# A change to a kernel

A Trainium2 kernel in raw Bass. Each change is traced through the code before it is run; then its result is given, and at the end why.

## The inputs

From the reference program:

~~~python
kernel_name = 'mk_prb_d1_jaxref_r8_17d16a'
~~~

The reference program's inputs, by name, type and shape:

~~~text
L0_attn_hidden_states: float32 [2, 2048, 256]
L0_attn_slope_rate: float32 [16, 1, 1]
L0_attn_w_qkv: float32 [6144, 256]
L0_attn_w_gate: float32 [2048, 256]
L0_attn_w_out: float32 [256, 2048]
L0_attn_norm_w: float32 [2048]
L0_ffn_router_w: float32 [256, 64]
L0_ffn_router_bias: float32 [64]
L0_ffn_wg: float32 [64, 256, 64]
L0_ffn_wu: float32 [64, 256, 64]
L0_ffn_wd: float32 [64, 64, 256]
L0_ffn_swg: float32 [2, 256, 256]
L0_ffn_swu: float32 [2, 256, 256]
L0_ffn_swd: float32 [2, 256, 256]
~~~

## The kernel

This version passes the check below. Parts that the changes do not touch are left out, as marked.

~~~python
from contextlib import ExitStack
import concourse.bass as bass
from concourse import mybir
F32 = mybir.dt.float32
F32R = mybir.dt.float32r
BF16 = mybir.dt.bfloat16
I32 = mybir.dt.int32
U32 = mybir.dt.uint32
ALU = mybir.AluOpType
ACT = mybir.ActivationFunctionType
AX = mybir.AxisListType
P = 128
B, N, D = 2, 2048, 256
T = B * N
KD = D // P
NH, HD = 16, 128
SB = 512
NSB = T // SB
CH = SB // P
SB_PER_SEQ = N // SB
NT = T // P
E, F, TOPK = 64, 64, 4
SLOT_TILES = T * TOPK // P + E
S, HS = 2, 256
FT = S * HS // P
LN_EPS = 1e-5
RMS_EPS = 1e-6
NSTEP = NH * NSB
SW = 2 * KD * 512 + FT * D
PLAIN, GATHER = 2, 8
ZERO_PARTS = NSB - 2
RING = 3
NPAIR = SLOT_TILES // 2
assert NPAIR == 2 * (GATHER - PLAIN) * NSB and NT == CH * (NH - GATHER)
WE = KD * 2 * F + P
GU = ((4, 5), (0, 1))
LINKS = 9
WC = KD * 4 * P
TAB = 2 * P + 2
def lightning_moe(nc, x, slope, wqkv, wgate, wout, norm_w, router_w, router_bias,
                  wexp, swg, swu, swd, out):
    xn_dram = nc.dram_tensor("xn_rows", [T, D], F32, kind="Internal").ap()
    slot_x = nc.dram_tensor("slot_x", [SLOT_TILES * P, D], F32, kind="Internal").ap()
    slot_y = nc.dram_tensor("slot_y", [SLOT_TILES * P, D], F32, kind="Internal").ap()
    tab_dram = nc.dram_tensor("decay_tables", [NH, P, TAB], F32, kind="Internal").ap()
    part = nc.dram_tensor("part", [T, D], F32, kind="Internal").ap()
    part2 = nc.dram_tensor("part2", [T, D], F32, kind="Internal").ap()
    top = ExitStack()
    with top:
        def sem(name):
            return top.enter_context(nc.semaphore(name))
        def sb_in(stack):
            return lambda name, shape, dt=F32: stack.enter_context(nc.sbuf_tensor(name, shape, dt))
        bank = [top.enter_context(nc.psum_tensor(f"bank{i}", [P, 512], F32)) for i in range(8)]
# ... lines 55 to 145 left out
        def head_weights(i):
            return keep(f"wh{i}", [P, WC + D], F32R), keep(f"wl{i}", [P, WC + D], F32R)
# ... lines 148 to 159 left out
        state = keep("state", [P, CH, HD])
        o2 = keep("o2", [P, SB])
        og = keep("og", [P, SB])
        ogh = keep("ogh", [P, SB], F32R)
# ... lines 164 to 167 left out
        hc1 = keep("hc1", [P, TAB])
        acc = keep("acc", [P, KD, T])
        ssq = keep("ssq", [P, T])
        w1 = head_weights(1)
        wh, wl, hc = (w0[0], w1[0]), (w0[1], w1[1]), (hc0, hc1)
# ... lines 173 to 179 left out
        x_loaded = [sem(f"x_loaded{u}") for u in range(RING)]
        slots_zero = sem("slots_zero")
        stats_done = sem("stats_done")
        aggr_done = sem("aggr_done")
        var_ready = sem("var_ready")
        rstd_ready = sem("rstd_ready")
        xn_ready = sem("xn_ready")
        xn_stored = sem("xn_stored")
        xT_mm = sem("xT_mm")
        xf_ready = sem("xf_ready")
# ... lines 190 to 194 left out
        pr_ready = sem("pr_ready")
        tab_stored = sem("tab_stored")
        slope_loaded = sem("slope_loaded")
        counted = sem("counted")
# ... lines 199 to 207 left out
        ecl_ready = sem("ecl_ready")
        routed = sem("routed")
        swh_ready = sem("swh_ready")
        swl_ready = sem("swl_ready")
# ... lines 212 to 217 left out
        part_ready = sem("part_ready")
        part_stored = sem("part_stored")
        raw_loaded = sem("raw_loaded")
        wos_ready = sem("wos_ready")
        wh_ready = sem("wh_ready")
        w_ready = sem("w_ready")
        zeroed = sem("zeroed")
        k_mm = sem("k_mm")
        v_mm = sem("v_mm")
# ... lines 227 to 246 left out
        state_zero = sem("state_zero")
        acc_added = sem("acc_added")
        og_ready = sem("og_ready")
        ssq_added = sem("ssq_added")
        row_loaded = [sem(f"row_loaded{r}") for r in range(CH)]
        idx_copied = sem("idx_copied")
        scattered = [sem(f"scattered{r}") for r in range(CH)]
        pair_loaded = [sem(f"pair_loaded{r}") for r in range(2)]
        xsT_mm = sem("xsT_mm")
# ... lines 256 to 287 left out
        slot_y_pair = slot_y.rearrange("(t c p) d -> t p c d", c=2, p=P)
        zero_parts = slot_x.rearrange("(q p n r) d -> q p n (r d)", q=ZERO_PARTS, p=P, r=2)
        def at(ap, i):
            rest = " ".join("abc"[1:len(ap.shape) - 1])
            return ap[bass.ds(i, 1)].rearrange(f"o a {rest} -> (o a) {rest}")
        def at_col(tensor, i):
            return tensor[:, bass.ds(i, 1), :].rearrange("p o n -> p (o n)")
        def chunks(ap):
            return ap.rearrange("p (c m) -> p c m", c=CH)
        def per_chunk(ap):
            return ap.unsqueeze(1).to_broadcast([P, CH, ap.shape[-1]])
        def halves(tensor):
            return tensor[:].rearrange("p (c d) -> p c d", c=2)
        def heads(eng, first_pair, last_pair, head):
            with eng.Fori(first_pair, last_pair) as hp:
                for par in range(2):
                    head(2 * hp + par, par)
        block = top.enter_context(nc.Block())
        @block.sync
        def _(sp):
            sp.dma_start(slope_b[:], slope.partition_broadcast(P)).then_inc(slope_loaded, 16)
            sp.dma_start(xin[0][:], x_grp[0]).then_inc(x_loaded[0], 16)
            for dst, src in ((rw[:], router_w.rearrange("(k p) e -> p k e", p=P)),
                             (rbias[:], router_bias.partition_broadcast(P))):
                sp.dma_start(dst, src).then_inc(consts_loaded, 16)
            w = sraw[:, 0:2 * KD * 512].rearrange("p (i k s h) -> p i k s h", i=2, k=KD, s=S)
            for i, src in enumerate((swg, swu)):
                for s in range(S):
                    sp.dma_start(w[:, i, :, s, :], src[s].rearrange("(k p) h -> p k h", p=P)).then_inc(sraw_loaded, 16)
            sp.dma_start(sraw[:, 2 * KD * 512:].rearrange("p (t d) -> p t d", d=D),
                         swd.rearrange("s (t p) d -> p (s t) d", p=P)).then_inc(sdown_loaded, 16)
            for u in range(1, RING):
                sp.dma_start(xin[u][:], x_grp[u]).then_inc(x_loaded[u], 16)
            def store_rows(g):
                sp.wait_ge(xn_ready, CH * (g + 1))
                sp.dma_start(xn_grp[g], xn[:]).then_inc(xn_stored, 16)
            def group(g):
                if g < NSB - 1:
                    store_rows(g + 1)
                sp.wait_ge(part_ready, CH * (g + 1))
                if g < NSB - RING:
                    sp.dma_start(xin[g % RING][:], x_grp[g + RING]).then_inc(x_loaded[g % RING], 16)
                sp.dma_start(part_grp[g], res4[:]).then_inc(part_stored, 16)
                if g < ZERO_PARTS:
                    sp.dma_start(zero_parts[g], zeros[:].unsqueeze(1).to_broadcast([P, SLOT_TILES // 2 // ZERO_PARTS, 2 * D])).then_inc(slots_zero, 16)
            sp.wait_ge(dve_const, 3)
            sp.wait_ge(tab_ready, 3)
            sp.dma_start(tab_dram.rearrange("h p n -> p h n"), tab[:]).then_inc(tab_stored, 16)
            store_rows(0)
            for g in range(NSB - 2):
                group(g)
            def load_head(h):
                w = raw[:, 0:WC].rearrange("p (k n) -> p k n", k=KD)
                sp.dma_start(w[:, :, 0:3 * HD], at(wqkv, h)).then_inc(raw_loaded, 16)
                sp.dma_start(w[:, :, 3 * HD:4 * HD], at(wgate, h)).then_inc(raw_loaded, 16)
                sp.dma_start(raw[:, WC:WC + D], at(wout, h)).then_inc(raw_loaded, 16)
                sp.dma_start(raw[:, WC + D:WC + D + 1], at(norm_w, h)).then_inc(raw_loaded, 16)
                sp.dma_start(raw[:, WC + D + 1:], at(tab_dram, h)).then_inc(raw_loaded, 16)
            def next_head(h):
                sp.wait_ge(w_ready, h + 1)
                load_head((h + 1) % NH)
            sp.wait_ge(tab_stored, 16)
            load_head(0)
            for g in range(NSB - 2, NSB):
                group(g)
            for h in range(PLAIN):
                next_head(h)
            for r in range(CH):
                sp.wait_ge(scattered[r], 16 * TOPK * NT // CH)
            sp.wait_ge(routed, 1)
            def load_pair(q, r):
                sp.dma_start(xs[r][:], at(slot_x_pair, q)).then_inc(pair_loaded[r], 16)
                for j in range(2):
                    e = sp.value_load(etab[0:1, bass.ds(q * 2 + j, 1)], min_val=0, max_val=E - 1)
                    sp.dma_start(we[r][:, j, :], at(wexp, e)).then_inc(pair_loaded[r], 16)
            def expert_step(m, more):
                for r in range(2):
                    q = 2 * m + r
                    sp.wait_ge(y_mm, q + 1)
                    if more:
                        load_pair(q + 2, r)
                    sp.wait_ge(ys_ready, q + 1)
                    sp.dma_start(at(slot_y_pair, q), ys[r][:]).then_inc(y_stored[r], 16)
            for r in range(2):
                load_pair(r, r)
            def expert_head(h, par):
                next_head(h)
                expert_step((h - PLAIN) * NSB, True)
                with sp.Fori(1, NSB) as b:
                    expert_step((h - PLAIN) * NSB + b, True)
            heads(sp, PLAIN // 2, GATHER // 2 - 1, expert_head)
            expert_head(GATHER - 2, 0)
            m = (GATHER - 1 - PLAIN) * NSB
            next_head(GATHER - 1)
            expert_step(m, True)
            with sp.Fori(1, NSB - 1) as b:
                expert_step(m + b, True)
            expert_step(m + NSB - 1, False)
            for r in range(2):
                sp.wait_ge(y_stored[r], 16 * NPAIR // 2)
            def gather_head(h, par):
                next_head(h)
                t0 = (h - GATHER) * CH
                for c2 in range(2):
                    for r in range(2):
                        sp.wait_ge(part2_stored[r], 16 * ((h - GATHER) * 2 + c2))
                        sp.dma_start(xr[r][:], at(part_tile, t0 + 2 * c2 + r)).then_inc(xr_loaded[r], 16)
                    for r in range(2):
                        sp.wait_ge(summed, TOPK * (t0 + 2 * c2 + r + 1))
                        sp.dma_start(at(part2_tile, t0 + 2 * c2 + r), xr[r][:]).then_inc(part2_stored[r], 16)
            sp.wait_ge(part_stored, 16 * NSB)
            heads(sp, GATHER // 2, NH // 2, gather_head)
            for r in range(2):
                sp.wait_ge(part2_stored[r], 16 * NT // 2)
            for r in range(4):
                sp.dma_start(halves(res[r]), part2_pair[r]).then_inc(res_loaded[r], 16)
            with sp.Fori(0, NT // 8 - 1) as q:
                for r in range(4):
                    sp.wait_ge(final, 8 * q + 2 * (r + 1))
# ... lines 407 to 410 left out
            for r in range(4):
                sp.wait_ge(final, NT - 8 + 2 * (r + 1))
                sp.dma_start(out_pair[NT // 2 - 4 + r], halves(res[r])).then_inc(out_stored[r], 16)
            for r in range(4):
                sp.wait_ge(out_stored[r], 16 * NT // 8)
        @block.gpsimd
        def _(pool):
# ... lines 418 to 431 left out
            def normalise(g):
                pool.wait_ge(var_ready, g + 1)
                pool.tensor_tensor(rs[:], ve[:], mhalf[:], ALU.pow).then_inc(rstd_ready, 1)
                pool.wait_ge(rstd_ready, g + 1)
                pool.wait_ge(xn_stored, 16 * g)
                pool.wait_ge(xT_mm, g)
                pool.nop(nofuse=True)
                for c in range(CH // 2):
                    pool.tensor_scalar(xn[:, c, :], xin[g % RING][:, c, :], mv[:, c, 0:1], rs[:, c:c + 1],
                                       ALU.subtract, ALU.mult).then_inc(xn_ready, 1)
            normalise(0)
            pool.wait_ge(tables, 2 * NH)
            pool.affine_select(out=tab[:, :, 0:P], in_=tab[:, :, 0:P], pattern=[[0, NH], [1, P]], compare_op=ALU.is_ge,
                               fill=0.0, base=0, channel_multiplier=-1).then_inc(tab_ready, 1)
            for g in range(1, NSB):
                normalise(g)
            pool.wait_ge(k_mm, 1)
            pool.wait_ge(ecl_ready, 1)
            pool.wait_ge(pr_ready, 1)
            pool.memset(ogh[:].bitcast(F32), 0.0).then_inc(zeroed, 1)
            pool.memset(ogl[:].bitcast(F32), 0.0).then_inc(zeroed, 1)
            pool.wait_ge(part_stored, 16 * NSB)
            pool.wait_ge(xn_stored, 16 * NSB)
            pool.wait_ge(slots_zero, 16 * ZERO_PARTS)
            pool.wait_ge(tab_stored, 16)
            for k in range(KD):
                pool.memset(acc[:, k, :], 0.0).then_inc(zeroed, 1)
            pool.memset(ssq[:], 0.0).then_inc(zeroed, 1)
            with pool.Fori(0, NT // CH) as q:
                pool.wait_ge(pos_ready, q + 1)
                for r in range(CH):
                    t = q * CH + r
                    pool.wait_ge(scattered[r], 16 * TOPK * q)
                    pool.nop(nofuse=True)
                    pool.tensor_copy(cur_pos[r][:], at_col(pos, t)).then_inc(idx_copied, 1)
                    pool.dma_start(row[:, r, :], at(xn_tile, t)).then_inc(row_loaded[r], 16)
                for r in range(CH):
                    t = q * CH + r
                    pool.wait_ge(idx_copied, t + 1)
                    pool.wait_ge(row_loaded[r], 16 * (q + 1))
                    pool.nop(nofuse=True)
                    for k in range(TOPK):
                        pool.indirect_dma_start(out=slot_x, out_offset=bass.IndirectOffsetOnAxis(cur_pos[r][:, k:k + 1], 0),
                                                in_=row[:, r, :], in_offset=None).then_inc(scattered[r], 16)
            for r in range(2):
                pool.wait_ge(y_stored[r], 16 * NPAIR // 2)
            with pool.Fori(0, NT // 2) as q:
                for r in range(2):
                    t = q * 2 + r
# ... lines 481 to 487 left out
                    for k in range(TOPK):
                        pool.indirect_dma_start(out=yk[r][:, k, :], out_offset=None, in_=slot_y,
                                                in_offset=bass.IndirectOffsetOnAxis(picked[r][:, k:k + 1], 0)).then_inc(gathered[r], 16)
            pool.wait_ge(rmsv_ready, 1)
            pool.tensor_tensor(rms[:], rmsv[:], mhalf2[:], ALU.pow).then_inc(rms_ready, 1)
        @block.scalar
        def _(act):
            def rows_T(g):
                act.wait_ge(xT_mm, g + 1)
                act.wait_ge(shl_ready, FT * g)
                act.nop(nofuse=True)
                for k in range(KD):
                    act.copy(xh[:, k, bass.ds(g * SB, SB)], bank[k][:]).then_inc(xh_ready, 1)
                for k in range(KD):
                    act.copy(xf[:, k, :], bank[k][:]).then_inc(xf_ready, 1)
# ... lines 503 to 512 left out
            def group(g, more):
                def gate(ft):
                    act.wait_ge(sgu_mm, g * FT + ft + 1)
                    if ft == 0:
                        act.wait_ge(logits_mm, g + 1)
                    act.activation(ssg[ft % 2], bank[GU[ft % 2][0]][:], ACT.Silu).then_inc(ssg_ready, 1)
                def high(ft):
                    act.wait_ge(sh_ready, g * FT + ft + 1)
                    if ft == 0:
                        act.wait_ge(down_mm, 2 * g)
                    act.copy(shh[:, ft, :], sh[ft % 2]).then_inc(shh_ready, 1)
                act.activation(warm[:], ones[:], ACT.Silu)
                gate(0)
                high(0)
                gate(1)
                high(1)
                gate(2)
                gate(3)
                high(2)
                high(3)
                if more:
                    rows_T(g + 1)
            with act.Fori(0, NSB - 1) as g:
                group(g, True)
            def split_high_in(h, par):
                act.wait_ge(raw_loaded, 80 * (h + 1))
                act.copy(wh[par][:, 0:WC], raw[:, 0:WC]).then_inc(wh_ready, 1)
            def split_high_out(h, par):
                act.wait_ge(wos_ready, h + 1)
                act.copy(wh[par][:, WC:WC + D], wos[:]).then_inc(wh_ready, 1)
            def step(i, experts, next_weights=()):
                m = 2 * (i - PLAIN * NSB)
                def turned(r):
                    act.wait_ge(xsT_mm, m + r + 1)
                    act.copy(xsT[:].rearrange("p j k m -> p (j k m)"), bank[6][:]).then_inc(xsT_ready, 1)
                def silu_pair(r):
                    act.wait_ge(gu_mm, m + r + 1)
                    g = bank[7][:, 0:4 * F].rearrange("p (j f) -> p j f", j=2)[:, :, 0:F]
                    act.activation(sg[:], g, ACT.Silu).then_inc(sg_ready, 1)
                def result(r):
                    act.wait_ge(y_mm, m + r + 1)
                    act.wait_ge(y_stored[r], 8 * m)
                    for half in range(2):
                        ins = act.copy(ys[r][:, :, half * P:(half + 1) * P], bank[7 - half][:, 0:2 * P].rearrange("p (j m) -> p j m", j=2))
                    ins.then_inc(ys_ready, 1)
                act.wait_ge(k_mm, i + 1)
                act.activation(kT[:], bank[0][:], ACT.Silu).then_inc(k_silu, 1)
                if experts:
                    turned(0)
                act.wait_ge(v_mm, i + 1)
                act.activation(vT[:], bank[1][:], ACT.Silu).then_inc(v_silu, 1)
                if experts:
                    silu_pair(0)
                act.wait_ge(q_mm, i + 1)
                act.activation(qT[:], bank[2][:], ACT.Silu).then_inc(q_silu, 1)
                act.wait_ge(vT_mm, i + 1)
                act.copy(vt[:], bank[4][:]).then_inc(vt_ready, 1)
                if experts:
                    result(0)
                act.wait_ge(g_mm, i + 1)
                act.wait_ge(og_ready, i)
                act.activation(tg[:], bank[0][:], ACT.Tanh, scale=0.5).then_inc(tanh_done, 1)
                if experts:
                    turned(1)
                    silu_pair(1)
                    result(1)
                if next_weights:
                    act.wait_ge(zeroed, 3)
                    split_high_in(*next_weights)
                act.wait_ge(o_mm, i + 1)
                act.wait_ge(ssq_added, i)
                act.activation(o2[:], bank[5][:], ACT.Square).then_inc(o2_ready, 1)
                if next_weights:
                    split_high_out(*next_weights)
                act.wait_ge(og_ready, i + 1)
                act.copy(ogh[:], og[:]).then_inc(ogh_ready, 1)
            split_high_in(0, 0)
            split_high_out(0, 0)
            group(NSB - 1, False)
            act.wait_ge(lc_ready, NSB)
            act.activation(lc[:].rearrange("p t e -> p (t e)"), lc[:].rearrange("p t e -> p (t e)"), ACT.Exp).then_inc(pr_ready, 1)
            def head(experts):
                def run(h, par):
                    step(h * NSB, experts, (h + 1, 1 - par))
                    with act.Fori(1, NSB) as b:
                        step(h * NSB + b, experts)
                return run
            for h in range(PLAIN):
                head(False)(h, h % 2)
            act.wait_ge(wgt_ready, 1)
            heads(act, PLAIN // 2, GATHER // 2, head(True))
            heads(act, GATHER // 2, NH // 2, head(False))
        @block.vector
        def _(dve):
# ... lines 607 to 611 left out
            dve.wait_ge(pool_step, 7)
            dve.tensor_scalar(ns_all[:], slope_b[:], -1.0, None, ALU.mult).then_inc(route, 1)
            dve.tensor_scalar(dm0[:], dm[:], 0.0, None, ALU.max).then_inc(dve_const, 1)
            dve.wait_ge(route, 1)
            dve.tensor_tensor(karg[:], kcol[:], ns_all[:], ALU.mult).then_inc(dve_const, 1)
            NCONST = 1
            def statistics(g, q, u):
# ... lines 619 to 626 left out
                dve.wait_ge(aggr_done, CH * (g + 1))
                dve.tensor_scalar(ve[:], mv[:, :, 1], LN_EPS, None, ALU.add).then_inc(var_ready, 1)
            def rows_low(g):
                dve.wait_ge(xf_ready, KD * (g + 1))
                dve.nop(nofuse=True)
                for k in range(KD):
                    dve.tensor_tensor(xl[:, k, bass.ds(g * SB, SB)], bank[k][:],
                                      xh[:, k, bass.ds(g * SB, SB)].bitcast(F32), ALU.subtract).then_inc(xl_ready, 1)
            def normalise(g, u, first):
                dve.wait_ge(rstd_ready, g + 1)
                dve.wait_ge(xn_stored, 16 * g)
                dve.wait_ge(xT_mm, g)
                dve.nop(nofuse=True)
                for c in range(first, CH):
                    dve.tensor_scalar(xn[:, c, :], xin[u][:, c, :], mv[:, c, 0:1], rs[:, c:c + 1],
                                      ALU.subtract, ALU.mult).then_inc(xn_ready, 1)
# ... lines 643 to 650 left out
            def group(g, q, u, more):
                n = [0]
                def link(ins):
                    n[0] += 1
                    ins.then_inc(route, 1)
                    dve.wait_ge(route, NCONST + g * LINKS + n[0])
                def shared(ft):
                    j = g * FT + ft
                    dve.wait_ge(ssg_ready, j + 1)
                    if ft >= 2:
                        dve.wait_ge(shl_ready, j - 1)
                    dve.tensor_tensor(sh[ft % 2], ssg[ft % 2], bank[GU[ft % 2][1]][:], ALU.mult).then_inc(sh_ready, 1)
                def shared_low(ft):
                    j = g * FT + ft
                    dve.wait_ge(shh_ready, j + 1)
                    dve.tensor_tensor(shl[:, ft, :], sh[ft % 2], shh[:, ft, :].bitcast(F32), ALU.subtract).then_inc(shl_ready, 1)
# ... lines 667 to 669 left out
                dve.tensor_tensor(lc[:, bass.ds(g * CH, CH), :], lg, mx[:].unsqueeze(2).to_broadcast([P, CH, E]), ALU.subtract).then_inc(lc_ready, 1)
                link(dve.tensor_tensor(lgb[:], lg, per_chunk(rbias[:]), ALU.add))
                dve.nop(nofuse=True)
                for c in range(CH):
                    ins = dve.max(m8[:, c, :], lgb[:, c, :])
                    link(ins) if c == CH - 1 else None
                dve.nop(nofuse=True)
                for c in range(CH):
                    ins = dve.max_index(i8[:, c, :], m8[:, c, :], lgb[:, c, :])
                    link(ins) if c == CH - 1 else None
                idx = idxf[:, bass.ds(g * CH * TOPK, CH * TOPK)]
                link(dve.tensor_copy(idx.rearrange("p (c k) -> p c k", c=CH), i8[:, :, 0:TOPK]))
# ... lines 682 to 689 left out
                dve.nop(nofuse=True)
                with nc.allow_low_precision(reason="counts below 256 are exact"):
                    dve.tensor_reduce(mask[:], oh[:].rearrange("p (c k) e -> p c e k", k=TOPK), AX.X, ALU.add).then_inc(mask_ready, 1)
                shared_low(1)
                if more:
# ... lines 695 to 703 left out
                dve.nop(nofuse=True)
                link(dve.tensor_reduce(rank[:, bass.ds(g * CH * TOPK, CH * TOPK)], prod[:], AX.X, ALU.add))
                link(dve.tensor_reduce(mgrp[:], mask[:].rearrange("p c e -> p e c"), AX.X, ALU.add))
                dve.tensor_tensor(macc[:], macc[:], mgrp[:], ALU.add).then_inc(macc_ready, 1)
                assert n[0] == LINKS, n
                if more:
                    rows_low(g + 1)
                dve.wait_ge(part_stored, 16 * g)
                for c in range(CH):
                    dve.wait_ge(down_mm, 2 * g + c // 2 + 1)
                    half = (c % 2) * D
                    dve.tensor_tensor(res4[:, c, :], xin[u][:, c, :], bank[6 + c // 2][:, half:half + D],
                                      ALU.add).then_inc(part_ready, 1)
            def scale_out(h):
                dve.wait_ge(raw_loaded, 80 * (h + 1))
                dve.tensor_scalar(wos[:], raw[:, WC:WC + D], raw[:, WC + D:WC + D + 1], 0.5,
                                  ALU.mult, ALU.mult).then_inc(wos_ready, 1)
            def split_low_in(h, par):
                dve.wait_ge(wh_ready, 2 * (h + 1))
                dve.tensor_tensor(wl[par][:, 0:WC], raw[:, 0:WC], wh[par][:, 0:WC].bitcast(F32), ALU.subtract)
            def split_low_out(h, par):
                dve.tensor_tensor(wl[par][:, WC:WC + D], wos[:], wh[par][:, WC:WC + D].bitcast(F32), ALU.subtract)
                dve.tensor_copy(hc[par][:], raw[:, WC + D + 1:]).then_inc(w_ready, 1)
            with dve.Fori(0, NSB // RING) as q:
                for u in range(RING):
                    group(q * RING + u, q, u, True)
# ... lines 730 to 735 left out
            def link(ins):
                done[0] += 1
                ins.then_inc(base_step, 1)
                dve.wait_ge(base_step, done[0])
            dve.wait_ge(tot_mm, 1)
            dve.tensor_scalar(tot_a[:], bank[3][:, CH * E:CH * E + E], float(P - 1), None, ALU.add).then_inc(counted, 1)
            dve.wait_ge(counted, 1)
            link(dve.tensor_single_scalar(tot_s[:], tot_a[:], P.bit_length() - 1, ALU.logical_shift_right))
            link(dve.tensor_copy(cnt[:], tot_s[:]))
            link(dve.tensor_tensor_scan(incl[:], cnt[:], zero_e[:], 0.0, ALU.add, ALU.add))
            link(dve.tensor_tensor(base[:], incl[:], cnt[:], ALU.subtract))
            link(dve.tensor_scalar(base2[:], base[:], float(P), None, ALU.mult))
            for j in range(2):
                link(dve.tensor_scalar(le[:, j, :], incl[:], tcol[:, j:j + 1], None, ALU.is_le))
            link(dve.tensor_reduce(ecol[:], le[:], AX.X, ALU.add))
            dve.tensor_scalar(ecl[:], ecol[:], float(E - 1), None, ALU.min).then_inc(ecl_ready, 1)
            def side(n, ins):
                ins.then_inc(side_step, 1)
                dve.wait_ge(side_step, n)
            def one_hot(n, b):
                idx = idxf[:, bass.ds(b * CH * TOPK, CH * TOPK)]
                side(n + 1, dve.tensor_tensor(oh[:], iota_e[:].unsqueeze(1).to_broadcast([P, CH * TOPK, E]),
                                              idx.unsqueeze(2).to_broadcast([P, CH * TOPK, E]), ALU.is_equal))
            def choose(n, values):
                side(n + 2, dve.tensor_tensor(prod[:].rearrange("p (c k) e -> p c k e", k=TOPK),
                                              oh[:].rearrange("p (c k) e -> p c k e", k=TOPK), values, ALU.mult))
            def place_first(b):
                one_hot(3 * b, b)
            def place_next(b):
                choose(3 * b, base2[:].unsqueeze(1).unsqueeze(1).to_broadcast([P, CH, TOPK, E]))
            def place_last(b):
                side(3 * b + 3, dve.tensor_reduce(posf[:], prod[:], AX.X, ALU.add))
                dve.nop(nofuse=True)
                dve.tensor_tensor(pos[:, bass.ds(b * CH, CH), :].rearrange("p t k -> p (t k)"), posf[:],
                                  rank[:, bass.ds(b * CH * TOPK, CH * TOPK)], ALU.add).then_inc(pos_ready, 1)
            def weigh_first(b):
                one_hot(3 * NSB + 4 * b, b)
            def weigh_next(b):
                choose(3 * NSB + 4 * b, lc[:, bass.ds(b * CH, CH), :].unsqueeze(2).to_broadcast([P, CH, TOPK, E]))
            def weigh_last(b):
                dve.nop(nofuse=True)
                side(3 * NSB + 4 * b + 3, dve.tensor_reduce(pk[:, bass.ds(b * CH, CH), :].rearrange("p c k -> p (c k)"), prod[:], AX.X, ALU.add))
                dve.nop(nofuse=True)
                side(3 * NSB + 4 * b + 4, dve.tensor_reduce(z[:, bass.ds(b * CH, CH)], lc[:, bass.ds(b * CH, CH), :], AX.X, ALU.add))
            def weights():
                n = 7 * NSB
                side(n + 1, dve.reciprocal(zi[:], z[:]))
                side(n + 2, dve.tensor_tensor(pz[:], pk[:], zi[:].unsqueeze(2).to_broadcast([P, NT, TOPK]), ALU.mult))
                side(n + 3, dve.tensor_reduce(ps4[:], pz[:], AX.X, ALU.add))
                side(n + 4, dve.reciprocal(pi4[:], ps4[:]))
                dve.tensor_tensor(wgt[:], pz[:], pi4[:].unsqueeze(2).to_broadcast([P, NT, TOPK]), ALU.mult).then_inc(wgt_ready, 1)
            def add_out(i, b_prev):
                for k in range(KD):
                    dve.wait_ge(zeroed, 3 + k)
                    dve.wait_ge(out_mm, KD * i + k + 1)
                    dve.wait_ge(acc_added, KD * i + k)
                    a = acc[:, k, bass.ds(b_prev * SB, SB)]
                    dve.tensor_tensor(a, a, bank[3 + k][:], ALU.add).then_inc(acc_added, 1)
            def step(i, b, b_prev, par, experts, zero_count=None, beside=(), next_weights=(), next_out=None):
                m = 2 * (i - PLAIN * NSB)
                dkT = per_chunk(hc[par][:, 0:P])
                qd = per_chunk(hc[par][:, P:2 * P])
                kd, bd = hc[par][:, 2 * P:2 * P + 1], hc[par][:, 2 * P + 1:2 * P + 2]
                def gated(r):
                    dve.wait_ge(sg_ready, m + r + 1)
                    up = bank[7][:, 0:4 * F].rearrange("p (j f) -> p j f", j=2)[:, :, F:2 * F]
                    dve.tensor_tensor(he[:], sg[:].unsqueeze(2).to_broadcast([P, 2, 2, F]),
                                      up.unsqueeze(2).to_broadcast([P, 2, 2, F]), ALU.mult).then_inc(he_ready, 1)
                def gated_T(r):
                    dve.wait_ge(hT_mm, m + r + 1)
                    dve.tensor_copy(hT[:].rearrange("p j m -> p (j m)"), bank[6][:, 0:2 * P]).then_inc(hT_ready, 1)
                if beside:
                    beside[0](b)
                if zero_count is not None:
                    dve.wait_ge(state_step, 4 * i)
                    dve.memset(state[:, 0, :], 0.0).then_inc(state_zero, 1)
                if experts:
                    gated(0)
                    gated_T(0)
                if zero_count is not None:
                    dve.wait_ge(state_zero, zero_count)
                dve.wait_ge(q_silu, i + 1)
                dve.tensor_tensor(chunks(qp[:]), chunks(qT[:]), qd, ALU.mult).then_inc(qp_ready, 1)
                dve.wait_ge(kT_mm, i + 1)
                dve.tensor_scalar(kp[:], bank[3][:], kd, None, ALU.mult).then_inc(kp_ready, 1)
                if beside:
                    beside[1](b)
                if next_weights:
                    split_low_in(*next_weights)
                if next_out is not None:
                    scale_out(next_out)
                dve.wait_ge(s_mm, i + 1)
                dve.tensor_tensor(chunks(sm[:]), chunks(bank[1][:]), dkT, ALU.mult).then_inc(sm_ready, 1)
                if experts:
                    gated(1)
                dve.wait_ge(kv_mm, i + 1)
                for c in range(CH - 1):
                    dve.wait_ge(state_step, 4 * i + c)
                    dve.scalar_tensor_tensor(state[:, c + 1, :], state[:, c, :], bd, chunks(bank[2][:])[:, c, :],
                                             ALU.mult, ALU.add).then_inc(state_step, 1)
                if experts:
                    gated_T(1)
                add_out(i, b_prev)
                if beside:
                    beside[2](b)
                if next_weights:
                    split_low_out(*next_weights)
                dve.wait_ge(o_mm, i + 1)
                dve.wait_ge(state_step, 4 * i + CH - 1)
                dve.scalar_tensor_tensor(state[:, 0, :], state[:, CH - 1, :], bd, chunks(bank[2][:])[:, CH - 1, :],
                                         ALU.mult, ALU.add).then_inc(state_step, 1)
                dve.wait_ge(tanh_done, i + 1)
                dve.wait_ge(o2_ready, i + 1)
                dve.scalar_tensor_tensor(og[:], tg[:], 1.0, bank[5][:], ALU.add, ALU.mult).then_inc(og_ready, 1)
                dve.wait_ge(ssq_added, i)
                dve.wait_ge(zeroed, 5)
                q = ssq[:, bass.ds(b * SB, SB)]
                dve.tensor_tensor(q, q, o2[:], ALU.add).then_inc(ssq_added, 1)
                dve.wait_ge(ogh_ready, i + 1)
                dve.tensor_tensor(ogl[:], og[:], ogh[:].bitcast(F32), ALU.subtract).then_inc(ogl_ready, 1)
            def combine(t, n, r):
                dve.wait_ge(summed, TOPK * t)
                dve.nop(nofuse=True)
                dve.tensor_copy(cols[:], at_col(wgt, t)).then_inc(cols_ready, 1)
                dve.wait_ge(cols_ready, t + 1)
                dve.wait_ge(xr_loaded[r], 16 * (n + 1))
                dve.wait_ge(gathered[r], 16 * TOPK * (n + 1))
                for k in range(TOPK):
                    dve.wait_ge(summed, TOPK * t + k)
                    dve.scalar_tensor_tensor(xr[r][:], yk[r][:, k, :], cols[:, k:k + 1], xr[r][:],
                                             ALU.mult, ALU.add).then_inc(summed, 1)
            def head(experts, gather, beside=()):
                def run(h, par):
                    t0 = (h - GATHER) * CH
                    n0 = (h - GATHER) * 2
                    step(h * NSB, 0, NSB - 1, par, experts, 2 * h + 1, beside, (), h + 1)
                    for b in range(1, SB_PER_SEQ) if gather else ():
                        combine(t0 + b - 1, n0 + (b - 1) // 2, (b - 1) % 2)
                        step(h * NSB + b, b, b - 1, par, experts)
                    if not gather:
                        with dve.Fori(1, SB_PER_SEQ) as b:
                            step(h * NSB + b, b, b - 1, par, experts, None, beside)
                    b = SB_PER_SEQ
                    if gather:
                        combine(t0 + CH - 1, n0 + 1, 1)
                    step(h * NSB + b, b, b - 1, par, experts, 2 * h + 2, beside, (h + 1, 1 - par))
                    with dve.Fori(SB_PER_SEQ + 1, NSB) as b:
                        step(h * NSB + b, b, b - 1, par, experts, None, beside)
                return run
            dve.wait_ge(k_mm, 1)
            head(False, False, (place_first, place_next, place_last))(0, 0)
            dve.wait_ge(etab_mm, 1)
            dve.tensor_copy(etab[:], bank[6][0:1, 0:2 * P]).then_inc(routed, 1)
            dve.wait_ge(pr_ready, 1)
            head(False, False, (weigh_first, weigh_next, weigh_last))(1, 1)
            weights()
            dve.wait_ge(wgt_ready, 1)
            heads(dve, PLAIN // 2, GATHER // 2, head(True, False))
            heads(dve, GATHER // 2, NH // 2, head(False, True))
            add_out(NSTEP, NSB - 1)
            dve.wait_ge(rms_mm, 1)
            dve.tensor_scalar(rmsv[:], bank[0][:, 0:NT], 1.0 / (NH * HD), RMS_EPS, ALU.mult, ALU.add).then_inc(rmsv_ready, 1)
            dve.wait_ge(rms_ready, 1)
            for b in range(NSB):
                dve.wait_ge(accT_mm, b + 1)
                for c in range(CH):
# ... lines 902 to 907 left out
                    dve.scalar_tensor_tensor(o, bank[4 + 2 * (b % 2) + c // 2][:, half:half + D], rms[:, t:t + 1], o,
                                             ALU.mult, ALU.add).then_inc(final, 1)
        @block.tensor
        def _(pe):
            def rows_T(g):
                pe.wait_ge(xn_ready, CH * (g + 1))
                pe.wait_ge(xl_ready, KD * g)
                pe.wait_ge(sh_ready, FT * g)
                for k in range(KD):
                    for c in range(CH):
                        mm = pe.transpose(bank[k][:, c * P:(c + 1) * P], xn[:, c, k * P:(k + 1) * P], ident[:])
                mm.then_inc(xT_mm, 1)
# ... lines 920 to 923 left out
            def group(g, more):
                tok = bass.ds(g * SB, SB)
                pe.wait_ge(xf_ready, KD * (g + 1))
                pe.wait_ge(mask_ready, g)
                for c in range(CH):
                    for k in range(KD):
                        mm = pe.matmul(bank[2][:, c * E:(c + 1) * E], xf[:, k, c * P:(c + 1) * P], rw[:, k, :],
                                       start=(k == 0), stop=(k == KD - 1))
                mm.then_inc(logits_mm, 1)
                pe.wait_ge(swl_ready, 1)
                pe.wait_ge(xl_ready, KD * (g + 1))
                for ft in range(FT):
                    j = g * FT + ft
                    if ft >= 2:
                        pe.wait_ge(sh_ready, j - 1)
                    elif ft == 1:
                        pe.wait_ge(sh_ready, FT * g)
                    for i in range(2):
                        dst = bank[GU[ft % 2][i]][:]
                        for k in range(KD):
                            c0 = (i * KD + k) * 512 + ft * P
                            lh, ll = swh[:, c0:c0 + P], swl[:, c0:c0 + P]
                            pe.matmul(dst, lh, xh[:, k, tok], start=(k == 0), stop=False)
                            pe.matmul(dst, lh, xl[:, k, tok], start=False, stop=False)
                            mm = pe.matmul(dst, ll, xh[:, k, tok], start=False, stop=(k == KD - 1))
                    mm.then_inc(sgu_mm, 1)
                pe.wait_ge(mask_ready, g + 1)
                pe.wait_ge(macc_ready, g + 1)
                for c in range(CH):
                    o = bank[3][:, c * E:(c + 1) * E]
                    pe.matmul(o, upper[:], mask[:, c, :], start=True, stop=False)
                    for j in range(c):
                        pe.matmul(o, ones_bf[:], mask[:, j, :], start=False, stop=False)
                    mm = pe.matmul(o, ones_bf[:], macc[:], start=False, stop=True)
                mm.then_inc(rank_mm, 1)
                if more:
                    rows_T(g + 1)
                pe.wait_ge(swl_ready, 2)
                pe.wait_ge(shl_ready, FT * (g + 1))
                pe.wait_ge(part_ready, CH * g)
                for c in range(CH):
                    dst = bank[6 + c // 2][:, (c % 2) * D:(c % 2 + 1) * D]
                    for ft in range(FT):
                        c0 = 2 * KD * 512 + ft * D
                        rh, rl = swh[:, c0:c0 + D], swl[:, c0:c0 + D]
                        lh, ll = shh[:, ft, c * P:(c + 1) * P], shl[:, ft, c * P:(c + 1) * P]
                        pe.matmul(dst, lh, rh, start=(ft == 0), stop=False)
                        pe.matmul(dst, lh, rl, start=False, stop=False)
                        mm = pe.matmul(dst, ll, rh, start=False, stop=(ft == FT - 1))
                    if c % 2:
                        mm.then_inc(down_mm, 1)
            with pe.Fori(0, NSB - 1) as g:
                group(g, True)
            group(NSB - 1, False)
            pe.wait_ge(macc_ready, NSB + 1)
            pe.matmul(bank[3][:, CH * E:CH * E + E], ones_bf[:], macc[:], start=True, stop=True).then_inc(tot_mm, 1)
            def project(dst, par, which, b):
                for k in range(KD):
                    cols_ = slice((k * 4 + which) * P, (k * 4 + which + 1) * P)
                    tok = bass.ds(b * SB, SB)
                    lh, ll = wh[par][:, cols_], wl[par][:, cols_]
                    rh, rl = xh[:, k, tok], xl[:, k, tok]
                    pe.matmul(dst, lh, rh, start=(k == 0), stop=False)
                    pe.matmul(dst, lh, rl, start=False, stop=False)
                    mm = pe.matmul(dst, ll, rh, start=False, stop=(k == KD - 1))
                return mm
            def project_out(i, par):
                pe.wait_ge(ogl_ready, i)
                pe.wait_ge(zeroed, 2)
                for f in range(KD):
                    cols_ = slice(WC + f * P, WC + (f + 1) * P)
                    lh, ll = wh[par][:, cols_], wl[par][:, cols_]
                    dst = bank[3 + f][:]
                    pe.matmul(dst, lh, ogh[:], start=True, stop=False)
                    pe.matmul(dst, lh, ogl[:], start=False, stop=False)
                    pe.matmul(dst, ll, ogh[:], start=False, stop=True).then_inc(out_mm, 1)
            def step(i, b, par, par_prev, experts):
                ch = [slice(c * P, (c + 1) * P) for c in range(CH)]
                m = 2 * (i - PLAIN * NSB)
                def turn(r):
                    pe.wait_ge(pair_loaded[r], 24 * m + 48)
                    pe.wait_ge(ys_ready, m + r)
                    for j in range(2):
                        for k in range(KD):
                            o = (j * KD + k) * P
                            mm = pe.transpose(bank[6][:, o:o + P], xs[r][:, j, k * P:(k + 1) * P], ident[:])
                    mm.then_inc(xsT_mm, 1)
                def gate_up(r):
                    pe.wait_ge(xsT_ready, m + r + 1)
                    for j in range(2):
                        for k in range(KD):
                            mm = pe.matmul(bank[7][:, j * 2 * F:(j + 1) * 2 * F], xsT[:, j, k, :],
                                           we[r][:, j, k * 2 * F:(k + 1) * 2 * F], start=(k == 0), stop=(k == KD - 1))
                    mm.then_inc(gu_mm, 1)
                def turn_gated(r):
                    pe.wait_ge(he_ready, m + r + 1)
                    for j in range(2):
                        mm = pe.transpose(bank[6][:, j * P:(j + 1) * P], he[:, j, :, :].rearrange("p a f -> p (a f)"), ident[:])
                    mm.then_inc(hT_mm, 1)
                def down(r):
                    pe.wait_ge(hT_ready, m + r + 1)
                    for j in range(2):
                        for half in range(2):
                            ps = slice(half * F, (half + 1) * F)
                            mm = pe.matmul(bank[7 - half][:, j * P:(j + 1) * P], hT[ps, j, :], we[r][ps, j, 2 * KD * F:], start=True, stop=True)
                    mm.then_inc(y_mm, 1)
                pe.wait_ge(tanh_done, i)
                project(bank[0][:], par, 1, b).then_inc(k_mm, 1)
                if experts:
                    turn(0)
                pe.wait_ge(sm_ready, i)
                project(bank[1][:], par, 2, b).then_inc(v_mm, 1)
                if experts:
                    gate_up(0)
                pe.wait_ge(state_step, 4 * i)
                project(bank[2][:], par, 0, b).then_inc(q_mm, 1)
                if experts:
                    turn_gated(0)
                pe.wait_ge(k_silu, i + 1)
                pe.wait_ge(counted, 1)
                pe.wait_ge(acc_added, KD * i)
                for c in range(CH):
                    mm = pe.transpose(bank[3][:, ch[c]], kT[:, ch[c]], ident[:])
# ... lines 1047 to 1050 left out
                mm.then_inc(vT_mm, 1)
                if experts:
                    down(0)
                project(bank[0][:], par, 3, b).then_inc(g_mm, 1)
                if experts:
                    turn(1)
                pe.wait_ge(q_silu, i + 1)
                for c in range(CH):
                    mm = pe.matmul(bank[1][:, ch[c]], kT[:, ch[c]], qT[:, ch[c]], start=True, stop=True)
                mm.then_inc(s_mm, 1)
                if experts:
                    gate_up(1)
                pe.wait_ge(kp_ready, i + 1)
# ... lines 1064 to 1066 left out
                mm.then_inc(kv_mm, 1)
                if experts:
                    turn_gated(1)
                project_out(i, par_prev)
                if experts:
                    down(1)
                pe.wait_ge(sm_ready, i + 1)
# ... lines 1074 to 1079 left out
                mm.then_inc(o_mm, 1)
            def head(experts):
                def run(h, par):
                    pe.wait_ge(w_ready, h + 1)
                    step(h * NSB, 0, par, 1 - par, experts)
                    with pe.Fori(1, NSB) as b:
                        step(h * NSB + b, b, par, par, experts)
                return run
# ... lines 1088 to 1099 left out
            project_out(NSTEP, 1)
            pe.wait_ge(ssq_added, NSTEP)
            for t in range(NT):
                mm = pe.matmul(bank[0][:, t:t + 1], ssq[:, t * P:(t + 1) * P], ones[:], start=True, stop=True)
            mm.then_inc(rms_mm, 1)
            for b in range(NSB):
                pe.wait_ge(acc_added, KD * (NSTEP + 1))
                if b >= 2:
                    pe.wait_ge(final, CH * (b - 1))
# ... lines 1109 to 1114 left out
def kernel(**inputs):
# ... lines 1116 to 1140 left out
    args = [nc.dram_tensor(k, v.shape, mybir.dt.from_np(v.dtype), kind="ExternalInput").ap() for k, v in arrays.items()]
    args.append(nc.dram_tensor("out_rows", (T, D), F32, kind="ExternalOutput").ap())
# ... lines 1143 to 1146 left out
~~~

## The check

Each version is built for the chip and then run in the instruction-level simulator with its race detector on. The run must end, and the outputs must be finite and agree with the reference within bounds. A version can fail by a data race, a semaphore race, a deadlock, NaN or inf, wrong values, a read of memory that it has not written, or a refusal by the build. The simulator fills memory that was never written with NaN and refuses most reads of bytes that still belong to an earlier tile. The race detector takes semaphore waits and drains, with what follows from them, as order. Queue order serves between TensorE's matmuls and transposes, except in the row-tile case below; on another engine it does not order a compute instruction's write after an earlier compute instruction's read, whatever the distance. It also counts as data races, when nothing orders them, two engines on one PSUM bank and 32-partition quadrant, reads included; two matmuls from different row tiles of one tiling mode into one bank and quadrant; and two Pool instructions in which different Q7 cores both read or both write the same 16 partitions, the cores being counted from each operand's start partition. A wait on an engine's compute instruction covers its earlier compute instructions. Most reads of SBUF or PSUM bytes last written under another tensor's name are refused, padding included.

## Change 1, to the kernel above

~~~diff
--- before.py
+++ after.py
@@ -302,6 +302,11 @@
             with eng.Fori(first_pair, last_pair) as hp:
                 for par in range(2):
                     head(2 * hp + par, par)
+        def first_phase_stored(eng):
+            eng.wait_ge(part_stored, 16 * NSB)
+            eng.wait_ge(xn_stored, 16 * NSB)
+            eng.wait_ge(slots_zero, 16 * ZERO_PARTS)
+            eng.wait_ge(tab_stored, 16)
         block = top.enter_context(nc.Block())
         @block.sync
         def _(sp):
@@ -352,11 +357,9 @@
                 group(g)
             for h in range(PLAIN):
                 next_head(h)
-            for r in range(CH):
-                sp.wait_ge(scattered[r], 16 * TOPK * NT // CH)
-            sp.wait_ge(routed, 1)
-            def load_pair(q, r):
+            def load_rows(q, r):
                 sp.dma_start(xs[r][:], at(slot_x_pair, q)).then_inc(pair_loaded[r], 16)
+            def load_experts(q, r):
                 for j in range(2):
                     e = sp.value_load(etab[0:1, bass.ds(q * 2 + j, 1)], min_val=0, max_val=E - 1)
                     sp.dma_start(we[r][:, j, :], at(wexp, e)).then_inc(pair_loaded[r], 16)
@@ -365,21 +368,27 @@
                     q = 2 * m + r
                     sp.wait_ge(y_mm, q + 1)
                     if more:
-                        load_pair(q + 2, r)
+                        load_rows(q + 2, r)
+                        load_experts(q + 2, r)
                     sp.wait_ge(ys_ready, q + 1)
                     sp.dma_start(at(slot_y_pair, q), ys[r][:]).then_inc(y_stored[r], 16)
+            sp.wait_ge(routed, 1)
             for r in range(2):
-                load_pair(r, r)
+                load_experts(r, r)
+            for r in range(CH):
+                sp.wait_ge(scattered[r], 16 * TOPK * NT // CH)
+            for r in range(2):
+                load_rows(r, r)
             def expert_head(h, par):
+                expert_step((h - PLAIN) * NSB, True)
                 next_head(h)
-                expert_step((h - PLAIN) * NSB, True)
                 with sp.Fori(1, NSB) as b:
                     expert_step((h - PLAIN) * NSB + b, True)
             heads(sp, PLAIN // 2, GATHER // 2 - 1, expert_head)
             expert_head(GATHER - 2, 0)
             m = (GATHER - 1 - PLAIN) * NSB
+            expert_step(m, True)
             next_head(GATHER - 1)
-            expert_step(m, True)
             with sp.Fori(1, NSB - 1) as b:
                 expert_step(m + b, True)
             expert_step(m + NSB - 1, False)
@@ -450,13 +459,7 @@
             pool.wait_ge(pr_ready, 1)
             pool.memset(ogh[:].bitcast(F32), 0.0).then_inc(zeroed, 1)
             pool.memset(ogl[:].bitcast(F32), 0.0).then_inc(zeroed, 1)
-            pool.wait_ge(part_stored, 16 * NSB)
-            pool.wait_ge(xn_stored, 16 * NSB)
-            pool.wait_ge(slots_zero, 16 * ZERO_PARTS)
-            pool.wait_ge(tab_stored, 16)
-            for k in range(KD):
-                pool.memset(acc[:, k, :], 0.0).then_inc(zeroed, 1)
-            pool.memset(ssq[:], 0.0).then_inc(zeroed, 1)
+            first_phase_stored(pool)
             with pool.Fori(0, NT // CH) as q:
                 pool.wait_ge(pos_ready, q + 1)
                 for r in range(CH):
@@ -577,7 +580,7 @@
                     silu_pair(1)
                     result(1)
                 if next_weights:
-                    act.wait_ge(zeroed, 3)
+                    first_phase_stored(act)
                     split_high_in(*next_weights)
                 act.wait_ge(o_mm, i + 1)
                 act.wait_ge(ssq_added, i)
@@ -784,14 +787,18 @@
                 side(n + 3, dve.tensor_reduce(ps4[:], pz[:], AX.X, ALU.add))
                 side(n + 4, dve.reciprocal(pi4[:], ps4[:]))
                 dve.tensor_tensor(wgt[:], pz[:], pi4[:].unsqueeze(2).to_broadcast([P, NT, TOPK]), ALU.mult).then_inc(wgt_ready, 1)
-            def add_out(i, b_prev):
+            def add_out(i, b_prev, start=False):
+                if start:
+                    first_phase_stored(dve)
                 for k in range(KD):
-                    dve.wait_ge(zeroed, 3 + k)
                     dve.wait_ge(out_mm, KD * i + k + 1)
                     dve.wait_ge(acc_added, KD * i + k)
                     a = acc[:, k, bass.ds(b_prev * SB, SB)]
-                    dve.tensor_tensor(a, a, bank[3 + k][:], ALU.add).then_inc(acc_added, 1)
-            def step(i, b, b_prev, par, experts, zero_count=None, beside=(), next_weights=(), next_out=None):
+                    if start:
+                        dve.tensor_copy(a, bank[3 + k][:]).then_inc(acc_added, 1)
+                    else:
+                        dve.tensor_tensor(a, a, bank[3 + k][:], ALU.add).then_inc(acc_added, 1)
+            def step(i, b, b_prev, par, experts, zero_count=None, beside=(), next_weights=(), next_out=None, start=False):
                 m = 2 * (i - PLAIN * NSB)
                 dkT = per_chunk(hc[par][:, 0:P])
                 qd = per_chunk(hc[par][:, P:2 * P])
@@ -835,7 +842,7 @@
                                              ALU.mult, ALU.add).then_inc(state_step, 1)
                 if experts:
                     gated_T(1)
-                add_out(i, b_prev)
+                add_out(i, b_prev, start)
                 if beside:
                     beside[2](b)
                 if next_weights:
@@ -848,9 +855,11 @@
                 dve.wait_ge(o2_ready, i + 1)
                 dve.scalar_tensor_tensor(og[:], tg[:], 1.0, bank[5][:], ALU.add, ALU.mult).then_inc(og_ready, 1)
                 dve.wait_ge(ssq_added, i)
-                dve.wait_ge(zeroed, 5)
                 q = ssq[:, bass.ds(b * SB, SB)]
-                dve.tensor_tensor(q, q, o2[:], ALU.add).then_inc(ssq_added, 1)
+                if start:
+                    dve.tensor_copy(q, o2[:]).then_inc(ssq_added, 1)
+                else:
+                    dve.tensor_tensor(q, q, o2[:], ALU.add).then_inc(ssq_added, 1)
                 dve.wait_ge(ogh_ready, i + 1)
                 dve.tensor_tensor(ogl[:], og[:], ogh[:].bitcast(F32), ALU.subtract).then_inc(ogl_ready, 1)
             def combine(t, n, r):
@@ -864,26 +873,26 @@
                     dve.wait_ge(summed, TOPK * t + k)
                     dve.scalar_tensor_tensor(xr[r][:], yk[r][:, k, :], cols[:, k:k + 1], xr[r][:],
                                              ALU.mult, ALU.add).then_inc(summed, 1)
-            def head(experts, gather, beside=()):
+            def head(experts, gather, beside=(), start=False):
                 def run(h, par):
                     t0 = (h - GATHER) * CH
                     n0 = (h - GATHER) * 2
-                    step(h * NSB, 0, NSB - 1, par, experts, 2 * h + 1, beside, (), h + 1)
+                    step(h * NSB, 0, NSB - 1, par, experts, 2 * h + 1, beside, (), h + 1, start)
                     for b in range(1, SB_PER_SEQ) if gather else ():
                         combine(t0 + b - 1, n0 + (b - 1) // 2, (b - 1) % 2)
                         step(h * NSB + b, b, b - 1, par, experts)
                     if not gather:
                         with dve.Fori(1, SB_PER_SEQ) as b:
-                            step(h * NSB + b, b, b - 1, par, experts, None, beside)
+                            step(h * NSB + b, b, b - 1, par, experts, None, beside, (), None, start)
                     b = SB_PER_SEQ
                     if gather:
                         combine(t0 + CH - 1, n0 + 1, 1)
-                    step(h * NSB + b, b, b - 1, par, experts, 2 * h + 2, beside, (h + 1, 1 - par))
+                    step(h * NSB + b, b, b - 1, par, experts, 2 * h + 2, beside, (h + 1, 1 - par), None, start)
                     with dve.Fori(SB_PER_SEQ + 1, NSB) as b:
-                        step(h * NSB + b, b, b - 1, par, experts, None, beside)
+                        step(h * NSB + b, b, b - 1, par, experts, None, beside, (), None, start)
                 return run
             dve.wait_ge(k_mm, 1)
-            head(False, False, (place_first, place_next, place_last))(0, 0)
+            head(False, False, (place_first, place_next, place_last), True)(0, 0)
             dve.wait_ge(etab_mm, 1)
             dve.tensor_copy(etab[:], bank[6][0:1, 0:2 * P]).then_inc(routed, 1)
             dve.wait_ge(pr_ready, 1)
~~~

### Trace

1. Hunks in the diff's order.
 - `first_phase_stored(eng)`: new helper with four waits on part_stored, xn_stored, slots_zero and tab_stored.
 - Sync: `load_pair` splits into `load_rows` (xs, slot_x) and `load_experts` (we, etab). The first experts load before the scattered waits.
 - Sync: `expert_head` and the head GATHER - 1 run the first `expert_step` before `next_head` (raw, raw_loaded).
 - Pool: memsets of acc and ssq go; zeroed now ends at 2.
 - Scalar: `zeroed, 3` becomes the helper before `split_high_in` (wh[1]).
 - Vector: `add_out` and the ssq update copy instead of add when `start`; the `zeroed` waits go.
 - Vector: `step` and `head` pass `start`; only head 0 sets it.

2. Does each column of acc get its first write by copy? Head 0, i=0 uses b_prev = 7 and copies into columns 3584..4095. Then b=1 copies block 0, b=4 copies block 3 and b=7 copies block 6. All eight blocks are written once.
 Head 1, b=0 adds into block 7 on top of what i=0 copied. That is bank 3 and 4 from `project_out(0, ...)` with ogh and ogl zero, the same product the old code added to zero. Its weight half at i=0 is set by a call in lines left out, unchanged here. Contents agree with the old version.

3. ssq: for b=0..7 of head 0, `dve.tensor_copy(q, o2[:])` writes each block, and head 1 adds. The reader `pe.wait_ge(ssq_added, NSTEP)` follows all of it. The positional arguments `beside, (), None, start` and `beside, (), h + 1, start` match the signature of `step`. The copies are legal: PSUM or SBUF source, fp32 SBUF destination.

4. Any remaining wait on zeroed above 2? `project_out` waits for 2, and pool still increments twice, for ogh and ogl. The waits for 3, 3 + k and 5 are all removed, so no wait is left without its increments.

5. Can acc or ssq overwrite first-phase bytes still in use? The DVE write at i=0 follows `first_phase_stored(dve)` and `out_mm`. out_mm at 1 requires PE past `zeroed, 2`, and pool reaches that after `k_mm`, `ecl_ready` and `pr_ready`. So the former set of waits is covered by transitivity, DVE's own earlier reads among them.

6. wh[1] on ScalarE: the old `zeroed, 3` also carried ecl_ready. Does the new helper? ScalarE at i=0 has `k_mm`, `vT_mm` (PE past `counted, 1`) and `g_mm`, then the four stored counts and raw_loaded 160. The DVE chain after counted, from tot_s to ecl, is not covered. Whether its tiles share bytes with wh1 depends on allocations in the lines left out. This stays open as a possible race, with no printed address to prove it.

7. Early `load_experts`: `sp.wait_ge(routed, 1)` comes first and etab is written before that increment, so `value_load` reads written data. routed follows head 0 on DVE, hence the first-phase stores.
 The count for r=0 is two expert DMAs plus one row DMA, 48. PE's `pair_loaded[r], 24 * m + 48` at m=0 asks for all three, so their order does not matter. Later sets are issued only after `y_mm, q + 1`, with 48 more each. The rows still follow `scattered`. This closes.

8. The move of `next_head`: does anything that `expert_step` waits for need the load that now comes later? Counts of raw_loaded first. `load_head` issues five DMAs, 80. `load_head(0)` gives 80, `next_head(0)` 160 and `next_head(1)` 240. Entering `expert_head(2, 0)`, the count can reach 240 and no more until `next_head(2)` runs.

9. SP in `expert_head(2, 0)`: `expert_step(0, True)`. For r=0, q=0 it waits for y_mm 1 and ys_ready 1. For r=1, q=1 it waits for y_mm 2 and ys_ready 2. Only after that comes `next_head(2)`, whose `w_ready, 3` is met by head 1's fifth step, and then load_head(3).

10. PE at i=16, m=0: y_mm 2 comes from `down(1)`, which starts with `pe.wait_ge(hT_ready, 2)`. The step's `turn_gated(1)` before it waits for `he_ready, 2`. Both come from DVE, from `gated_T(1)` and `gated(1)`.

11. DVE at i=16: `head(True, False)` calls `step(h * NSB, 0, NSB - 1, par, experts, 2 * h + 1, beside, (), h + 1, start)`, so next_out = 3. The order inside is gated(0), gated_T(0), qp, kp, then `if next_out is not None: scale_out(next_out)`, then the s_mm wait, then `gated(1)`.
 `scale_out(3)` opens with `dve.wait_ge(raw_loaded, 80 * (h + 1))`, which is 320. The count stands at 240.

12. Could the 320 arrive another way? raw_loaded is incremented in the printed code only in `load_head`, on SP, and SP is held in step 9 at y_mm 2. Could y_mm reach 2 without DVE passing `scale_out`? down(0) supplies 1 only; down(1) needs `gated(1)`, behind `scale_out` in DVE's program. The Trainium skill gives VectorE a strict FIFO queue (the tensor engine page), so `gated(1)` cannot overtake the wait.

13. ScalarE for completeness: `result(1)` waits for y_mm 2 before `if next_weights`, so it also stands still. It was placed before the raw_loaded wait and would not by itself have closed a cycle. The loop is SP (y_mm 2), PE (he_ready 2), DVE (raw_loaded 320), SP. Before the change `next_head(2)` came first, so load 3 was issued without needing any expert pair.

14. The later repeats, heads 3 to 6 and GATHER - 1 = 7, have the same order, but the run never gets there. Gather heads keep `next_head` first.

15. Weighing: the copies, counts and the expert preload hold up. The dropped ecl_ready order for wh[1] is possible, resting on unseen addresses, and would be met earlier, in head 0. The cycle at i=16 is certain on every schedule and is shown by printed lines. The forecast is a hang at the first step of head 2, with a data race in head 0 as the lesser alternative.

Verdict before the run: it deadlocks (chance of passing: 2 in 100).

### Result

The version deadlocked.

~~~text
DeadlockException: Deadlock detected!
simulate(): machine quiescent with 11 timeline(s) still parked — deadlock:
  Core 0: SP waits for PE, PE waits for DVE, DVE waits for SP.
  The program has branches, so an instruction said to be still to come may never run.
  Core 0: SP is stuck at I-7143 (FusedRegOps, just before kernel.py:361): y_mm (Sem198) is 1 and must be >= 2. PE I-6052 (Matmult, kernel.py:1037) adds 1 on each pass of its loop, and PE is stuck in that loop at I-6084; 7 more instructions would add to it.
  Core 0: PE is stuck at I-6084 (Matmult, kernel.py:1030): he_ready (Sem195) is 1 and must be >= 2. DVE I-3639 (TensorTensor, kernel.py:809) adds 1 on each pass of its loop, and DVE is stuck in that loop at I-3658; 15 more instructions would add to it.
  Core 0: DVE is stuck at I-3658 (TensorScalarPtr, kernel.py:722): raw_loaded (Sem149) is 240 and must be >= 320. SP I-320 (DMACopy, kernel.py:346) would add 16, but comes 18 instructions after I-7143, where SP is stuck; 29 more instructions would add to it.
  Core 0: PL is stuck at I-1625 (EventSemaphore, just after kernel.py:477): y_stored0 (Sem200) is 16 and must be >= 768. SP I-258 (DM
~~~

## Trying a fix

Steps 8 to 12 found this cycle: SP lacks y_mm 2 (has 1), PE he_ready 2 (has 1), DVE raw_loaded 320 (has 240). Change 1's late `next_head` must follow q=0 but precede q=1's y_mm wait; head `GATHER - 1` repeats it. PL's line is cut.

~~~diff
--- before.py
+++ after.py
@@ -364,5 +364,5 @@
                     e = sp.value_load(etab[0:1, bass.ds(q * 2 + j, 1)], min_val=0, max_val=E - 1)
                     sp.dma_start(we[r][:, j, :], at(wexp, e)).then_inc(pair_loaded[r], 16)
-            def expert_step(m, more):
+            def expert_step(m, more, h=None):
                 for r in range(2):
                     q = 2 * m + r
@@ -373,4 +373,6 @@
                     sp.wait_ge(ys_ready, q + 1)
                     sp.dma_start(at(slot_y_pair, q), ys[r][:]).then_inc(y_stored[r], 16)
+                    if r == 0 and h is not None:
+                        next_head(h)
             sp.wait_ge(routed, 1)
             for r in range(2):
@@ -381,6 +383,5 @@
                 load_rows(r, r)
             def expert_head(h, par):
-                expert_step((h - PLAIN) * NSB, True)
-                next_head(h)
+                expert_step((h - PLAIN) * NSB, True, h)
                 with sp.Fori(1, NSB) as b:
                     expert_step((h - PLAIN) * NSB + b, True)
@@ -388,6 +389,5 @@
             expert_head(GATHER - 2, 0)
             m = (GATHER - 1 - PLAIN) * NSB
-            expert_step(m, True)
-            next_head(GATHER - 1)
+            expert_step(m, True, GATHER - 1)
             with sp.Fori(1, NSB - 1) as b:
                 expert_step(m + b, True)
~~~

On DVE `gated(0)` and `gated_T(0)` precede `scale_out`, so y_mm and ys_ready for q=0 need no new head load. `next_head` then raises raw_loaded to 320, which frees `gated(1)` and y_mm 2. Each head still gets one load of 80, and w_ready still guards raw. The main risk is a race that the hang hid. A pass is likely. Chance of passing: 77 in 100.

The patched version passed the check.

The pass confirms that `next_head(h)` after pair 0 of the first expert step ends the cycle; the patched version was not run on a chip. The patch cures the fault and gives up only the load's place behind pair 1. "must follow q=0" in the cause is false: the load needs only to precede q=1's y_mm wait, and the kernel before the change issued it ahead of both pairs. No race the forecast feared was reported.

## Why change 1 failed

The deciding rule is in the code: each engine's program reaches its waits in order, so a load that a step consumes has to be issued before its issuer waits for a result which that step produces after consuming it. Before the change `next_head(h)` stood first in each expert head and in head `GATHER - 1`, which protected these lines. A chip would hang too (not run); the Trainium skill's page on hangs lists unsatisfiable semaphore waits as a cause.

The trace in hindsight. Steps 8 to 12 decided it, and the message bears out their counts. Step 13 is right that ScalarE's y_mm wait is only a consequence.

Step 6 left open whether the dropped ecl_ready order lets `wh[1]` race; it rested on allocations left out. The patched version does not touch that hunk and passes the check, so the detector finds no race there; the addresses stay unseen. Step 2 left the weight half at i=0 to an unprinted call; the pass likewise shows no wrong values.

To carry over. When a prefetch on a queue is moved behind a wait for this step's compute, check whether that same step waits for the prefetched data before it produces the awaited result, and count the load semaphore at the step's entry.
